# A change to a kernel

A Trainium2 kernel in raw Bass. Each change is traced through the code before it is run; then its result is given, and at the end why.

## The inputs

From the reference program:

~~~python
kernel_name = 'mk_gps_d1_gnn_r8_5b1157'
~~~

The reference program's inputs, by name, type and shape:

~~~text
x: float32 [1250, 768]
src: int32 [40000]
dst: int32 [40000]
edge_type_3: int32 [40000]
L0_gnn_W1: float32 [3, 768, 768]
L0_gnn_q1: float32 [768, 4]
L0_gnn_k1: float32 [768, 4]
L0_gnn_b1: float32 [768]
L0_gnn_W2: float32 [3, 768, 768]
L0_gnn_q2: float32 [768, 1]
L0_gnn_k2: float32 [768, 1]
L0_gnn_b2: float32 [768]
L0_mix_W_qkv: float32 [768, 2304]
L0_mix_b_qkv: float32 [2304]
L0_mix_W_out: float32 [768, 768]
L0_mix_b_out: float32 [768]
L0_ffn_weight_t: int8 [768, 768]
L0_ffn_bias: float32 [768]
~~~

## The kernel

This version passes the check below. Parts that the changes do not touch are left out, as marked.

~~~python
from contextlib import ExitStack
import concourse.bass as bass
from concourse import mybir
F32 = mybir.dt.float32
F16 = mybir.dt.float16
BF16 = mybir.dt.bfloat16
I32 = mybir.dt.int32
I8 = mybir.dt.int8
U16 = mybir.dt.uint16
ALU = mybir.AluOpType
ACT = mybir.ActivationFunctionType
AX = mybir.AxisListType
ds = bass.ds
P = 128
N = 1250
D = 768
E = 40000
# ... lines 18 to 31 left out
ET = 125
NT = E // ET
# ... lines 34 to 40 left out
BLOCKS = [b for b0, b1 in PARTS for b in range(b0, b1)]
NRG = 4
ROWS = ((0, 4), (4, 8), (8, NB))
# ... lines 44 to 50 stand in the diff
NTAB = 96
GN = GW // WN
NG = ND // GW
# ... lines 54 to 58 left out
PM = 3 * K6
S0 = PRE * PM
SW = 2 * PM
# ... lines 62 to 75 stand in the diff
SPLIT = 16.0
def build(nc, x, src, dst, et, W1, q1, k1, b1, W2, q2, k2, b2, Wqkv, bqkv, Wo, bo, wf, bf, W1t, W2t, out):
    ctx = ExitStack()
    with ctx:
        def sem(name):
            return ctx.enter_context(nc.semaphore(name))
        base = 16512
        used = [base]
        def keep(name, shape, dt, size):
            n = size
            for s in shape[1:]:
                n *= s
            t = nc.alloc_sbuf_tensor_at(name, shape, dt, offset=used[0])
            used[0] += -(-n // 32) * 32
            return t
        def place(name, shape, dt, offset):
            return nc.alloc_sbuf_tensor_at(name, shape, dt, offset=base + KEEP + -(-offset // 32) * 32)
        ident = keep("ident", [P, P], F32, 4)
        ident16 = keep("ident16", [P, P], F16, 2)
# ... lines 95 to 101 stand in the diff
        stat = keep("stat", [P, 2, 2, 6], F32, 4)
        mv = keep("mv", [P, 4, 2], F32, 4)
        rstd = keep("rstd", [P, 4, 1], F32, 4)
        bq_col = keep("bq_col", [P, K6], F32, 4)
        cst = keep("cst", [P, 5 + K6], F32, 4)
        vare = keep("vare", [P, 2, 1], F32, 4)
        fmv = keep("fmv", [P, NDB, 2], F32, 4)
        frstd = keep("frstd", [P, NDB, 1], F32, 4)
        tick = keep("tick", [P, 2], F32, 4)
        ones = keep("ones", [P, P], F32, 4)
        wqk_hi = keep("wqk_hi", [P, K6, 2 * R * H], F16, 2)
# ... lines 113 to 120 stand in the diff
        bsplit = keep("bsplit", [P, 3, K6], BF16, 2)
        ocol = keep("ocol", [P, K6], F32, 4)
        o2col = keep("o2col", [P, K6], F32, 4)
        osplit = keep("osplit", [P, 3, K6], BF16, 2)
        bq1 = keep("bq1", [P, K6], F32, 4)
        nbq = keep("nbq", [P, K6], F32, 4)
        bone = keep("bone", [2 * 3, P], BF16, 2)
        assert used[0] <= base + KEEP, used
# ... lines 129 to 133 left out
        X = place("X", [P, NB, D], F32, 67584)
# ... lines 135 to 157 left out
        sel = place("sel", [2 * R * H, H, WU, R, WN], F32, 195840)
# ... lines 159 to 161 left out
        kbias = place("kbias", [P, 2 * K6], F32, 179456)
        kres = place("kres", [P, 2 * K6], F32, 179520)
        ksplit = place("ksplit", [P, 3, 2 * K6], BF16, 179584)
# ... lines 165 to 176 stand in the diff
        kq2 = place("kq2", [2 * R, NPAD], F32, 82944)
        CT = place("CT", [P, NWN, NB, R, WN], U16, 118464)
        assert 118464 + NWN * QN * 2 <= 194112
# ... lines 180 to 184 left out
        e_int = place("e_int", [P, 3, 3, ET], I32, 129024)
        e_flt = place("e_flt", [P, 3, 3, ET], F32, 133536)
        e_key = place("e_key", [P, 3, ET], F32, 138048)
# ... lines 188 to 199 stand in the diff
        patf = place("patf", [P, QN], F32, 154592)
        qr = place("qr", [32, R * H, WD], F32, 197920)
        mr = place("mr", [32, H, WK], F32, 106752)
# ... lines 203 to 245 left out
        ps = ctx.enter_context(nc.psum_tensor("ps", [P, 8, 512], F32))
# ... lines 247 to 256 left out
        ct_d = scratch("ct_d", (P, NWN, QN), U16)
# ... lines 258 to 320 left out
        e_const = sem("e_const")
        e_tr = sem("e_tr")
        e_row = sem("e_row")
        e_base = sem("e_base")
# ... lines 325 to 331 left out
        oh_rdy = [sem(f"oh_rdy{i}") for i in range(len(UNITS))]
        oh_free = [sem(f"oh_free{i}") for i in range(len(UNITS))]
        ct_cnt = sem("ct_cnt")
        ct_ev = sem("ct_ev")
        ct_out = [sem(f"ct_out{j}") for j in range(2)]
# ... lines 337 to 395 left out
        def weights_free(eng, c):
            if c < C_Q:
                eng.wait_ge(g_done, NB * (c + 1))
            elif c < C_O:
                eng.wait_ge(q_done, 3 * NRG * (c - C_Q + 1))
            else:
                eng.wait_ge(g_done, NB * (c - 1))
        CH = chunks()
        NE = 2 * NB + 2 * R * NB
        def products_of(w):
            return range((S0 + SW * w) // PM, (S0 + SW * (w + 1)) // PM)
# ... lines 407 to 413 stand in the diff
        W_K, W_V, W_S, W_Q = 0, NB, 3 * NB, 3 * NB + 3
        NHQ = 2 * K6
# ... lines 416 to 422 stand in the diff
        def store_xr(sp, m, i, j):
            r, h0 = m // 2, m % 2 * 2
            sp.dma_start(xr_d[h0:h0 + 2, r, ds(i, 1), :, :].rearrange("h o p n -> p (o h) n"),
                         ev[j][:, :].rearrange("p (h n) -> p h n", h=2)).then_inc(ev_out[j], 16)
        CH2 = [W2[r, :, c * CW:(c + 1) * CW].rearrange("(k p) n -> p k n", p=P) for r in range(R) for c in range(2)]
        C_Q, C_O, C_X = 4, 6, 8
# ... lines 429 to 448 left out
        def load_table(sp, i):
            sp.dma_start(qbc[i % 2][:, :, :], tq_d[:, i % R * H + i // R, :].unsqueeze(0).to_broadcast([P, 2, ND])).then_inc(qb_in[i % 2], 16)
# ... lines 451 to 460 left out
        def store_h(sp, h, parts=(0, 1)):
# ... lines 462 to 490 left out
        def _(sp):
            for p in range(NB // 2 - 1):
                sp.dma_start(X[:, 2 * p:2 * p + 2, :], x[2 * p * P:(2 * p + 2) * P, :].rearrange("(b p) d -> p b d", p=P)).then_inc(x_in[p], 16)
# ... lines 494 to 496 left out
            sp.dma_start(X[:, NB - 2, :], x[(NB - 2) * P:(NB - 1) * P, :]).then_inc(x_in[NB // 2 - 1], 16)
            sp.wait_ge(consts_done, 1)
            sp.dma_start(X[0:TAIL, NB - 1, :], x[(NB - 1) * P:N, :]).then_inc(x_in[NB // 2 - 1], 16)
            for a, arr in enumerate((src, dst, et)):
                rows = arr.rearrange("(t e) -> t e", e=ET)
                sp.dma_start(e_int[:, 0:2, a, :], rows[0:2 * P, :].rearrange("(c p) e -> p c e", p=P)).then_inc(e_in, 16)
                sp.dma_start(e_int[0:NT - 2 * P, 2, a, :], rows[2 * P:NT, :]).then_inc(e_in, 16)
# ... lines 504 to 664 left out
            for u in range(WU):
                for r in range(R):
                    sp.dma_start(kbc2[u * KN + r * WN:u * KN + (r + 1) * WN, :],
                                 kq2_d[R + r, 0:ND].unsqueeze(0).to_broadcast([WN, ND])).then_inc(k2_in, 16)
            sp.dma_start(qr2[0:NW, :, :], kq2_d[0:R, 0:ND].rearrange("a (w d) -> w a d", d=WD)).then_inc(q2_in, 16)
            def weights_piece2(m, k):
                sp.dma_start(wst[m % 2][:, ds(k, 1), :], CH2[m][:, ds(k, 1), :]).then_inc(w_in[m % 2], 16)
            for m in range(2 * R):
# ... lines 673 to 679 left out
                def block_pair(m, ii):
                    if M2_0 <= m < M2_0 + 3:
                        for jw in range(2):
                            w = 2 * (NB // 2 * (m - M2_0) + ii) + jw
                            sp.wait_ge(mk2_step, 2 * w + 1)
                            sp.dma_start(mb2[jw][0:WK, :], mb_d[ds(w, 1), :, :].rearrange("o p n -> (o p) n")).then_inc(mb_in[jw], 16)
# ... lines 686 to 690 left out
                    if m == M2_0 + 3:
                        for u in range(2):
                            b = 2 * ii + u
                            sp.dma_start(x2[0][:, ds(b, 1), 0:2 * D], x2_d[0, ds(b, 1), :, :].rearrange("b p n -> p b n")).then_inc(x2_in[0], 16)
# ... lines 695 to 736 left out
        def _(pool):
            pool.memset(X[:, NB - 1, :], 0.0).then_inc(consts_done, 1)
# ... lines 739 to 742 left out
            pool.memset(cst[:, 2:3], 128.0 - MAGIC)
            pool.memset(cst[:, 4 + K6:5 + K6], -128.0)
            pool.memset(cst[:, 4:4 + K6], 0.0)
            pool.memset(cst[:, 3:4], -BIG).then_inc(consts_done, 1)
            pool.wait_ge(consts_done, 2)
            pool.affine_select(out=ident[:, :], in_=ident[:, :], compare_op=ALU.not_equal, fill=1.0, base=0,
# ... lines 749 to 772 stand in the diff
            def rstd_part(j, n, mean_var, out, rows=P, factor=1.0):
                pool.wait_ge(mv_done, n + 1)
                if factor == 1.0:
                    pool.tensor_tensor(vare[0:rows, j, :], mean_var[0:rows, 1:2], cst[0:rows, 0:1], ALU.add).then_inc(vare_done, 1)
                else:
                    pool.tensor_scalar(vare[0:rows, j, :], mean_var[0:rows, 1:2], 1e-5, factor ** -2, ALU.add, ALU.mult).then_inc(vare_done, 1)
                pool.wait_ge(vare_done, n + 1)
                pool.tensor_tensor(out[0:rows, :], vare[0:rows, j, :], cst[0:rows, 1:2], ALU.pow).then_inc(rstd_done, 1)
            def bias_parts():
# ... lines 782 to 785 left out
                pool.tensor_tensor(kres[:, :], kbias[:, :], ksplit[:, 0, :], ALU.subtract).then_inc(ob_step, 1)
# ... lines 787 to 789 left out
                pool.tensor_tensor(kbias[:, :], kres[:, :], ksplit[:, 1, :], ALU.subtract).then_inc(ob_step, 1)
# ... lines 791 to 793 left out
            for n in range(NB):
# ... lines 795 to 798 left out
                pool.tensor_tensor(nmr[:, j, :], cst[:, 4:5], mv[:, j, 0:1], ALU.subtract).then_inc(nmr_done, 1)
                rstd_part(n % 2, n, mv[:, j, :], rstd[:, j, :])
                pool.wait_ge(rstd_done, n + 1)
# ... lines 802 to 823 stand in the diff
            pool.wait_ge(qk_ready, 64)
            pool.tensor_scalar(qkn[:, :, :, :], qkn[:, :, :, :], SPLIT, None, ALU.mult).then_inc(qk_ready, 1)
            pool.tensor_scalar(qkn2[:, :, :], qkn2[:, :, :], SPLIT, None, ALU.mult).then_inc(qk_ready, 1)
# ... lines 827 to 830 left out
            pool.tensor_tensor(qk[:, :, 1, :].rearrange("p k (t h) -> p k t h", t=2), qkn[:, :, :, :], qk[:, :, 0, :].rearrange("p k (t h) -> p k t h", t=2), ALU.subtract).then_inc(qk_ready, 1)
            pool.tensor_tensor(qk2[:, :, 1, :], qkn2[:, :, :], qk2[:, :, 0, :], ALU.subtract).then_inc(qk_ready, 1)
            pool.wait_ge(bias_in, 64)
            pool.tensor_tensor(ocol[:, :], ocol[:, :], o2col[:, :], ALU.add).then_inc(ob_step, 1)
            pool.tensor_tensor(bq1[:, :], bq_col[:, :], ones[:, 0:K6], ALU.add)
            pool.tensor_tensor(nbq[:, :], cst[:, 4:4 + K6], bq_col[:, :], ALU.subtract).then_inc(bq_done, 1)
# ... lines 837 to 840 left out
            pool.tensor_tensor(o2col[:, :], ocol[:, :], osplit[:, 0, :], ALU.subtract).then_inc(ob_step, 1)
# ... lines 842 to 844 left out
            pool.tensor_tensor(ocol[:, :], o2col[:, :], osplit[:, 1, :], ALU.subtract).then_inc(ob_step, 1)
# ... lines 846 to 849 left out
            pool.tensor_tensor(bres[:, :], bcol[:, :], bsplit[:, 0, :], ALU.subtract).then_inc(bf_step, 1)
# ... lines 851 to 853 left out
            pool.tensor_tensor(bcol[:, :], bres[:, :], bsplit[:, 1, :], ALU.subtract).then_inc(bf_step, 1)
# ... lines 855 to 858 left out
            pool.wait_ge(ct_ev, NWP + 1)
            pool.memset(sel[:, :, :, :, :], 0.0).then_inc(sel_done, 1)
            pool.wait_ge(sel_done, 1)
            for h in range(H):
                for u in range(WU):
                    last = pool.affine_select(out=sel[:, h, u, :, :], in_=sel[:, h, u, :, :], compare_op=ALU.not_equal, fill=1.0, base=-(R * H + h),
                                              pattern=[[-H, R], [0, WN]], channel_multiplier=1)
# ... lines 866 to 886 left out
            def p_low(g, r, ss):
                for j in range(2):
# ... lines 889 to 891 left out
                    pool.tensor_tensor(pl2[j][:, 0:GW], p2[j][:, :], ph2[j][:, 0:GW], ALU.subtract).then_inc(plo_done, 1)
# ... lines 893 to 909 left out
        def _(act):
            def w_hi_part(c):
# ... lines 912 to 914 left out
                act.activation(w_hi[c % 2][:, :, :], wst[c % 2][:, :, :], ACT.Copy).then_inc(w_hi_done, 1)
            def normalise(p):
                for n in (2 * p, 2 * p + 1):
                    act.wait_ge(nmr_done, 2 * n + 2)
                    act.activation(xn[n % 2][:, :], X[:, n, :], ACT.Identity, bias=nmr[:, n % 4, :], scale=rstd[:, n % 4, :]).then_inc(ln_done, 1)
            def high_parts(p):
                for j in range(2):
                    for hf in range(2):
                        i = 2 * p + j
                        act.wait_ge(tr_done, 2 * i + hf + 1)
                        act.activation(xt_hi[:, 3 * hf:3 * hf + 3, i * P:(i + 1) * P],
                                       ps[:, 2 * j + hf, 0:3 * P].rearrange("p (k n) -> p k n", k=3), ACT.Copy).then_inc(th_done, 1)
            act.sem_inc(ct_ev, 1)
            act.sem_inc(ct_out[0], 16)
            act.sem_inc(ct_out[1], 16)
# ... lines 930 to 936 stand in the diff
                act.activation(ev_m[j][:, :], ev_m[j][:, :], ACT.Exp, scale=-1.0).then_inc(kv_e, 1)
            def first_keys(n):
# ... lines 939 to 964 left out
            with act.Fori(0, NB // 2) as ii:
                for j in range(2):
# ... lines 967 to 969 left out
                    keys(n, 6 + j, j)
                    window_out(W_K + 2 * ii + j, 2 * j, cb, j, ii)
# ... lines 972 to 978 stand in the diff
                    for u in range(2):
                        act.wait_ge(g_done, (2 + c) * NB + 2 * ii + u + 1)
                        act.activation(sub(V, 2 * ii + u)[:, 3 * c:3 * c + 3, 0:P], ps[:, 6 + u, 0:CW].rearrange("p (k n) -> p k n", k=3), ACT.Copy).then_inc(g_free, 1)
                        window_out(W_V + 2 * m + u, 2 * u, cb, u, NB // 2 + m)
                w_hi_part(c + 4)
            for k in range(3):
                window_out(W_S + k, 6, cb, k % 2, 3 * NB // 2 + k // 2)
# ... lines 986 to 988 left out
            def wt_high(t):
# ... lines 990 to 992 left out
                act.activation(wt_hi[t % 6][:, :], wt[t % 6][:, :], ACT.Copy, scale=SPLIT).then_inc(wt_hi_done, 1)
# ... lines 994 to 1016 left out
            for i in range(NB):
                for hf in range(2):
                    act.wait_ge(y_tr, 2 * i + hf + 1)
                    act.activation(yt_hi[:, 3 * hf:3 * hf + 3, i * P:(i + 1) * P], ps[:, 2 + hf, 0:3 * P].rearrange("p (k n) -> p k n", k=3),
                                   ACT.Copy).then_inc(y_hi, 1)
                if i == 0:
                    act.activation(wqk_s[:, :, :], ps[:, 4, 0:K6 * 4 * R * H].rearrange("p (k s n) -> p k s n", k=K6, s=2)[:, :, 1, :], ACT.Copy, scale=SPLIT ** -2).then_inc(wqk_step, 1)
                    act.activation(wqk2_s[:, :, :], ps[:, 5, 0:K6 * 4 * R].rearrange("p (k s n) -> p k s n", k=K6, s=2)[:, :, 1, :], ACT.Copy, scale=SPLIT ** -2).then_inc(wqk_step, 1)
                if i == 1:
                    act.wait_ge(wqk_step, 4)
                    act.activation(wqk_hi[:, :, :], wqk_f[:, :, :], ACT.Copy).then_inc(wqk_step, 1)
                    act.activation(wqk2_hi[:, :, :], wqk2_f[:, :, :], ACT.Copy).then_inc(wqk_step, 1)
            for g, (b0, b1) in enumerate(ROWS):
                act.wait_ge(kr_done, g + 1)
                act.activation(kq[:, b0 * P:b1 * P], ps[0:2 * R * H, g, 0:(b1 - b0) * P], ACT.Copy).then_inc(kr_out, 1)
            act.wait_ge(kc_free, 1)
            act.activation(kcol_leak[:, :, :], kcol[:, :, R * H:2 * R * H], ACT.Copy, scale=0.2).then_inc(kl_done, 1)
            act.sem_inc(ev_out[0], 16)
            act.sem_inc(ev_out[1], 16)
            def node_values(n):
# ... lines 1037 to 1039 left out
                act.activation(kbc[0:WK, h, :].rearrange("p (q n) -> p q n", q=3), ps[0:WK, b:b + 3, 0:ND // 3], ACT.Copy).then_inc(kb_done, 1)
            node_values(0)
            node_values(1)
            def xr_part(n):
                if n % NB == 0 and n == 2 * NB:
                    act.wait_ge(g_free, 6 * NB + 2)
                if n >= 2 * NB:
                    act.wait_ge(ev_out[n % 2], 16 * ((n - 2 * NB) // 2) + 16)
                    act.wait_ge(g_done, 4 * NB + n + 1)
                    act.activation(ev[n % 2][:, :], ps[:, 6 + n % 2, 0:CW], ACT.Copy).then_inc(g_free, 1)
# ... lines 1050 to 1103 left out
            def head_sums(h):
                if h >= 1:
                    act.wait_ge(hf_done, 2 * h)
                for q, (b0, b1) in enumerate(PARTS):
                    act.wait_ge(mm_done, (h + 1) * R * NB + (2 if h < H - 1 else q + 1))
                    bank = bank_of(h, b0)
# ... lines 1110 to 1203 left out
            for g in range(NG):
                for r in range(R):
# ... lines 1206 to 1208 left out
                    else:
                        for ss in range(NB // 2):
                            exponentials2(g, r, ss)
                            if 1 <= ss <= 3:
                                act.wait_ge(wf_in, 16)
                                k2 = slice(2 * ss - 2, 2 * ss)
                                act.activation(wf16[:, k2, :], wf8[:, k2, :].bitcast(I8), ACT.Copy).then_inc(wf_done, 1)
# ... lines 1216 to 1226 left out
        def _(dve):
# ... lines 1228 to 1232 left out
            def tables(k):
                if k == 0:
# ... lines 1235 to 1239 left out
                    dve.scalar_tensor_tensor(e_key[0:rest, 2, :], e_flt[0:rest, 2, 1, :], 3.0, e_flt[0:rest, 2, 2, :], ALU.mult, ALU.add).then_inc(e_step, 1)
# ... lines 1241 to 1251 left out
                elif k == 1:
# ... lines 1253 to 1260 left out
                    for rows, c in edges:
                        last = dve.tensor_scalar(e_blk[0:rows, c, :], e_blk[0:rows, c, :], MAGIC, float(A_STEP), ALU.subtract, ALU.mult)
                    last.then_inc(blk_done, 1)
                    dve.wait_ge(blk_done, 3)
                    for rows, c in edges:
                        dve.tensor_tensor(e_code[0:rows, c, :], e_blk[0:rows, c, :], e_key[0:rows, c, :], ALU.add)
                        last = dve.scalar_tensor_tensor(e_lo[0:rows, c, :], e_blk[0:rows, c, :], -float(P) / A_STEP, e_flt[0:rows, c, 0, :], ALU.mult, ALU.add)
                    last.then_inc(blk_done, 1)
                    dve.wait_ge(consts_done, 5)
# ... lines 1270 to 1308 stand in the diff
                dve.wait_ge(st_done, 2 * n + 2)
                dve.memset(tick[:, j:j + 1], 0.0)
                dve.bn_aggr(mean_var[0:rows, :], stat[0:rows, j, :, :].rearrange("p a b -> p (a b)")).then_inc(mv_done, 1)
            def lo_half(i, j, hf):
                dve.wait_ge(th_done, 2 * i + hf + 1)
                dve.tensor_tensor(xt_lo[:, 3 * hf:3 * hf + 3, ds(i * P, P)],
                                  ps[:, 2 * j + hf, 0:3 * P].rearrange("p (k n) -> p k n", k=3),
                                  xt_hi[:, 3 * hf:3 * hf + 3, ds(i * P, P)], ALU.subtract).then_inc(tl_done, 1)
# ... lines 1317 to 1326 left out
            for i in range(len(UNITS)):
                dve.sem_inc(oh_free[i], 1)
            dve.sem_inc(cw_free, RR - 1)
            def one_hots(count, first):
                with dve.Fori(0, count) as jj:
                    n1 = dve.snap(first + jj + 1)
                    o = dve.snap(n1 & (RR - 1), min_val=0, max_val=RR - 1)
                    dve.wait_ge(cw_done, n1)
# ... lines 1335 to 1342 stand in the diff
                dve.wait_ge(w_hi_done, c + 1)
                dve.wait_ge(w_lo_done, c)
                if c >= 2:
                    weights_free(dve, c - 2)
                dve.tensor_tensor(w_lo[c % 2][:, :, :], wst[c % 2][:, :, :], w_hi[c % 2][:, :, :], ALU.subtract).then_inc(w_lo_done, 1)
            def count_part(w):
                one_hots(*window(dve, w))
            def k_part(c, n, bank, j, k_block):
                dve.wait_ge(kv_e, n + 1)
                dve.scalar_tensor_tensor(k_block[:, c * CW:(c + 1) * CW], ps[:, bank, 0:CW], 0.0, ev_m[j][:, :], ALU.max, ALU.add).then_inc(kv_out, 1)
# ... lines 1353 to 1375 left out
            first_key(5)
            w_lo_part(1)
            first_key(6)
# ... lines 1379 to 1385 stand in the diff
            for i0, i1 in ((0, 1), (1, NB // 2)):
                with dve.Fori(i0, i1) as ii:
# ... lines 1388 to 1413 left out
            def wt_low(t, k):
                dve.wait_ge(wt_hi_done, t + 1)
                dve.scalar_tensor_tensor(wt_lo[k][:, :], wt[k][:, :], SPLIT, wt_hi[k][:, :], ALU.mult, ALU.subtract).then_inc(wt_lo_done, 1)
            def query_out(n):
                g, q = n % NRG, n // NRG
                dve.wait_ge(q_ee, n + 1)
                dve.scalar_tensor_tensor(QF[:, q, g * RG:(g + 1) * RG], ps[:, g, 0:RG], bq1[:, q:q + 1], q_m[g][:, :],
                                         ALU.add, ALU.max).then_inc(q_out, 1)
            dve.wait_ge(bq_done, 1)
            for h in range(NHQ):
                count_part(W_Q + h)
                if h == 0:
                    dve.wait_ge(ct_out[0], 16 * (3 * NB // 2 + 2) + 16)
                    dve.wait_ge(ct_out[1], 16 * (3 * NB // 2 + 1) + 16)
# ... lines 1428 to 1454 left out
            for i in range(NB):
                if i + 1 < NB:
                    normalised(i + 1)
                for hf in range(2):
                    dve.wait_ge(y_hi, 2 * i + hf + 1)
                    dve.tensor_tensor(yt_lo[:, 3 * hf:3 * hf + 3, i * P:(i + 1) * P], ps[:, 2 + hf, 0:3 * P].rearrange("p (k n) -> p k n", k=3),
                                      yt_hi[:, 3 * hf:3 * hf + 3, i * P:(i + 1) * P], ALU.subtract).then_inc(y_lo, 1)
                if i == 0:
                    dve.wait_ge(wqk_step, 2)
                    dve.scalar_tensor_tensor(wqk_f[:, :, :], ps[:, 4, 0:K6 * 4 * R * H].rearrange("p (k s n) -> p k s n", k=K6, s=2)[:, :, 0, :], SPLIT ** -2,
                                             wqk_s[:, :, :], ALU.mult, ALU.add).then_inc(wqk_step, 1)
                    dve.scalar_tensor_tensor(wqk2_f[:, :, :], ps[:, 5, 0:K6 * 4 * R].rearrange("p (k s n) -> p k s n", k=K6, s=2)[:, :, 0, :], SPLIT ** -2,
                                             wqk2_s[:, :, :], ALU.mult, ALU.add).then_inc(wqk_step, 1)
# ... lines 1468 to 1665 left out
            def group_out(g, blocks=(0, 1)):
                dve.wait_ge(mm_done, H * R * NB + (g + 1) * R * NB + 2)
                for b in blocks:
                    k = 8 * g + 4 * b
                    bank = 4 * (g % 2) + 2 * b
# ... lines 1671 to 1674 left out
                    dve.tensor_scalar(oz[b][0:DB, 0:1], ps[0:DB, bank + 1, CW:CW + 1], 1e-30, None, ALU.max).then_inc(o_step, 1)
# ... lines 1676 to 1678 left out
                    for hf in range(2):
                        dve.scalar_tensor_tensor(y[0:DB, hf * CW:(hf + 1) * CW], ps[0:DB, bank + hf, 0:CW], oz[b][0:DB, 1:2],
                                                 ac[b][0:DB, hf * CW:(hf + 1) * CW], ALU.mult, ALU.add).then_inc(o_step, 1)
# ... lines 1682 to 1684 left out
            def quantise(b):
# ... lines 1686 to 1689 left out
                dve.tensor_scalar(fn[j][0:DB, :], fx[0:DB, b, :], fmv[0:DB, b, 0:1], frstd[0:DB, b, :], ALU.subtract, ALU.mult).then_inc(f_step, 1)
                dve.wait_ge(f_step, 2 * b + 1)
                dve.tensor_scalar(fn[j][0:DB, :], fn[j][0:DB, :], MAGIC, MAGIC + 127.0, ALU.add, ALU.min).then_inc(f_step, 1)
# ... lines 1693 to 1718 left out
            def block_out(b):
                dve.wait_ge(f_mm, b + 1)
                for hf in range(2):
                    cols = slice(hf * CW, (hf + 1) * CW)
                    dve.scalar_tensor_tensor(fx[0:DB, b, cols], ps[0:DB, 4 + 2 * (b % 2) + hf, 0:CW], 0.02 * 0.01, fx[0:DB, b, cols],
                                             ALU.mult, ALU.add).then_inc(f_out, 1)
# ... lines 1725 to 1729 left out
        def _(pe):
            pe.wait_ge(consts_done, 4)
            def table_rows():
                pe.wait_ge(e_step, 4)
                pe.wait_ge(blk_done, 4)
                for c, rows in enumerate((P, P, NT - 2 * P)):
                    o = slice(c * P, c * P + rows)
                    pe.transpose(ps[0:ET, 0, o], e_code[0:rows, c, :], ident[0:rows, 0:rows])
                    pe.transpose(ps[0:ET, 1, o], e_lo[0:rows, c, :], ident[0:rows, 0:rows])
                    for m in range(2):
# ... lines 1740 to 1749 stand in the diff
                    pe.wait_ge(ln_done, i + 1)
                    for hf in range(2):
                        if p >= 1:
                            pe.wait_ge(tl_done, 2 * i + hf + 1)
                        for k in range(3):
                            last = pe.transpose(ps[:, 2 * j + hf, k * P:(k + 1) * P], xn[j][:, (3 * hf + k) * P:(3 * hf + k + 1) * P], ident[:, :])
                        last.then_inc(tr_done, 1)
            def product(c, t_hi, t_lo, i, bank, bias=False):
# ... lines 1758 to 1773 left out
            def count_window(w, bank, count, first):
                pe.wait_ge(ct_ev, w + 1)
                for u in range(2):
                    pe.matmul(ps[:, bank + u, 0:2], ident16[:, :], zrow[:, 0:2], start=True, stop=False, skip_group_check=True)
                with pe.Fori(0, count) as jj:
                    n1 = pe.snap(first + jj + 1)
# ... lines 1780 to 1786 stand in the diff
            pe.wait_ge(w_lo_done, 1)
            first_product(0)
# ... lines 1789 to 1796 left out
            pe.wait_ge(e_row, 1)
            pair_transposes(3)
            first_product(5)
# ... lines 1800 to 1811 stand in the diff
                    pe.wait_ge(kv_out, 2 * NB + 1)
                with pe.Fori(0, NB // 2) as ii:
# ... lines 1814 to 1851 left out
            pe.wait_ge(ct_ev, W_S + 1)
            def query_part(n):
                g, q = n % NRG, n // NRG
                cc, fb = C_Q + q // 3, q % 3
                if n % (3 * NRG) == 0:
                    pe.wait_ge(w_lo_done, cc + 1)
# ... lines 1858 to 1891 left out
            def weighted(i):
                if i == 1:
                    pe.wait_ge(ct_ev, NWP + 1)
# ... lines 1895 to 2031 left out
            for m in range(2 * R):
                cc = C_2 + m
# ... lines 2034 to 2044 left out
            def unit_products2(g, r, s, j, first):
# ... lines 2046 to 2048 left out
                for b in range(2):
                    bank = 4 * (g % 2) + 2 * b
# ... lines 2051 to 2138 left out
~~~

## The check

Each version is built for the chip and then run in the instruction-level simulator with its race detector on. The run must end, and the outputs must be finite and agree with the reference within bounds. A version can fail by a data race, a semaphore race, a deadlock, NaN or inf, wrong values, a read of memory that it has not written, or a refusal by the build. The simulator fills memory that was never written with NaN and refuses most reads of bytes that still belong to an earlier tile.

## Change 1, to the kernel above

~~~diff
--- before.py
+++ after.py
@@ -44,7 +44,7 @@
 RG = NPAD // NRG
 BIG = -1e30
 GW = 2 * DB
-WN = 14
+WN = 7
 NWN = ND // WN
 KN = WN * R
 QN = NB * KN
@@ -62,14 +62,16 @@
 S1 = S0 + SW * NW
 LO_AT = (3, 8, 13, 18, 23, 28)
 CT_EARLY = 7
-TT = 5
-TG = 2 * TT
-UNITS = ((0, 4), (4, 7), (7, 10))
+TT = 3
+GW4 = 4
+TG = GW4 * TT
+UNITS = ((0, 4), (4, 8), (8, 12))
 RR = 4
 NTP = NT + 8
-MAXG = 2 * -(-NT // TT) - 1
+MAXG = GW4 * -(-NT // TT) - GW4 + 1
 WU = WD // WN
-NWP = NWN // 2
+NWP = NWN // GW4
+NQ = NTAB // GW4
 AW = P + 2
 A_STEP = 4096
 MAGIC = 12582912.0
@@ -95,7 +97,6 @@
         identb = keep("identb", [P, P], BF16, 2)
         pat = keep("pat", [P, QN], U16, 2)
         iota_l = keep("iota_l", [P, P], F16, 2)
-        neg_w = keep("neg_w", [P, NWN], F32, 4)
         kcol = keep("kcol", [P, NB, 2 * R * H], F32, 4)
         kcol_leak = keep("kcol_leak", [P, NB, R * H], F32, 4)
         mkt = keep("mkt", [P, H, NW], F32, 4)
@@ -113,8 +114,7 @@
         wqk_lo = keep("wqk_lo", [P, K6, 2 * R * H], F16, 2)
         wqk2_hi = keep("wqk2_hi", [P, K6, 2 * R], F16, 2)
         wqk2_lo = keep("wqk2_lo", [P, K6, 2 * R], F16, 2)
-        codeT = keep("codeT", [P, NTP], F32, 4)
-        sloT = keep("sloT", [P, NTP], F32, 4)
+        cs = keep("cs", [P, 2, NTP], F32, 4)
         zrow = keep("zrow", [P, 8], F16, 2)
         bcol = keep("bcol", [P, K6], F32, 4)
         bres = keep("bres", [P, K6], F32, 4)
@@ -165,12 +165,12 @@
         orow = place("orow", [3, D], BF16, 69120)
         one3 = place("one3", [3, P], BF16, 85824)
         oh_q = place("oh_q", [P, TG, QN], F16, 190720)
-        oh_p = place("oh_p", [P, TG, P], F16, 199136)
-        cb = [place(f"cb{j}", [P, 2 * QN], U16, 185344 + 1696 * j) for j in range(2)]
-        cc_ = [place(f"cc{j}", [P, 2 * QN], U16, 141312 + 1696 * j) for j in range(2)]
-        cw = place("cw", [P, RR, TG], F32, 173056)
-        sw = place("sw", [P, RR, TG], F32, 173248)
-        tabrow = place("tabrow", [1, NTAB], I32, 173440)
+        oh_p = place("oh_p", [P, TG, P], F16, 195776)
+        cb = [place(f"cb{j}", [P, GW4 * QN], U16, 185344 + 1696 * j) for j in range(2)]
+        cc_ = [place(f"cc{j}", [P, GW4 * QN], U16, 141312 + 1696 * j) for j in range(2)]
+        cw = place("cw", [P, RR, 2, TG], F32, 173056)
+        tabrow = place("tabrow", [1, NTAB + 2 * NQ], I32, 173440)
+        neg_w = place("neg_w", [P, NWN, 2], F32, 174016)
         ev = [place(f"ev{j}", [P, CW], F32, 67584 + 1536 * j) for j in range(2)]
         ev2 = [place(f"ev2_{j}", [P, 2, CW], F16, 67584 + 1536 * j) for j in range(2)]
         hn = [place(f"hn{j}", [P, NDB, CW], F32, 72288 + 15360 * j) for j in range(2)]
@@ -188,12 +188,13 @@
         tmm = place("tmm", [P, 3, 2], F32, 139552)
         tbc = place("tbc", [P, 3, 2, NTAB], F32, 139584)
         srow = place("srow", [NTAB, 2, NT], F32, 141920)
-        wlo = place("wlo", [NTAB, 2], F32, 144480)
+        wlo = place("wlo", [NTAB, 2, 2], F32, 144480)
         tix = place("tix", [NTAB, 2, NT], F32, 144512)
         ovl = place("ovl", [NTAB, NT], F32, 147072)
         wrk = place("wrk", [NTAB, NT], F32, 148352)
-        tab = place("tab", [NTAB, 8], F32, 149632)
-        ltri = place("ltri", [NTAB, 2, NTAB // 2], F32, 149696)
+        tab = place("tab", [NTAB, 2, 8], F32, 149632)
+        ltri = place("ltri", [NTAB, 2, NQ], F32, 149696)
+        wrk2 = place("wrk2", [NTAB, NT], F32, 138048)
         e_blk = place("e_blk", [P, 3, ET], F32, 150080)
         e_code = place("e_code", [P, 3, ET], F32, 151584)
         e_lo = place("e_lo", [P, 3, ET], F32, 153088)
@@ -407,7 +408,7 @@
         def mask_bank(w):
             return 4 if w % 2 else 1
         def window(eng, w):
-            word = eng.value_load(tabrow[0:1, ds(w + NTAB // 2, 1)], min_val=1, max_val=(NWP * MAXG << 16) + MAXG)
+            word = eng.value_load(tabrow[0:1, ds(w + NTAB, 1)], min_val=1, max_val=(NWP * MAXG << 16) + MAXG)
             count = eng.snap(word & 65535, min_val=1, max_val=MAXG)
             first = eng.snap(word >> 16, min_val=0, max_val=NWP * MAXG)
             return count, first
@@ -416,7 +417,7 @@
         assert W_Q + NHQ == NWP and WT_TILES == K6 * K6
         def store_window(sp, w, stage, u):
             sp.wait_ge(ct_ev, w + 2)
-            sp.dma_start(ct_d[:, ds(2 * w, 2), :].rearrange("p o n -> p (o n)"), stage[u][:, :]).then_inc(ct_out[u], 16)
+            sp.dma_start(ct_d[:, ds(GW4 * w, GW4), :].rearrange("p o n -> p (o n)"), stage[u][:, :]).then_inc(ct_out[u], 16)
         def load_windows(sp, w0, w1, which):
             sp.dma_start(CT[:, WU * w0:WU * w1, :, :, :].rearrange("p w a r d -> p (w a r d)"),
                          ct_d[:, WU * w0:WU * w1, :].rearrange("p w n -> p (w n)")).then_inc(ct_in[which], 16)
@@ -749,24 +750,25 @@
                                pattern=[[-1, P]], channel_multiplier=1).then_inc(consts_done, 1)
             pool.wait_ge(consts_done, 3)
             pool.tensor_copy(ident16[:, :], ident[:, :]).then_inc(consts_done, 1)
-            pool.iota(wlo[:, :], [[KN - 1, 2]], base=0, channel_multiplier=KN, allow_small_or_imprecise_dtypes=True)
+            pool.iota(wlo[:, :, :], [[KN * NTAB, 2], [KN - 1, 2]], base=0, channel_multiplier=KN, allow_small_or_imprecise_dtypes=True)
             pool.iota(tix[:, 0, :], [[1, NT]], base=1, channel_multiplier=0, allow_small_or_imprecise_dtypes=True)
             pool.iota(tix[:, 1, :], [[1, NT]], base=1000, channel_multiplier=0, allow_small_or_imprecise_dtypes=True)
-            pool.memset(codeT[:, NT:NTP], -1e4)
-            pool.memset(sloT[:, NT:NTP], 0.0)
+            pool.memset(cs[:, 0, NT:NTP], -1e4)
+            pool.memset(cs[:, 1, NT:NTP], 0.0)
             pool.memset(zrow[:, :], 0.0)
             pool.memset(bone[:, :], 8.0)
-            pool.affine_select(out=ltri[:, 0, :], in_=ones[0:NTAB, 0:NTAB // 2], compare_op=ALU.is_gt, fill=0.0, base=2,
-                               pattern=[[2, NTAB // 2]], channel_multiplier=-1)
-            pool.affine_select(out=ltri[:, 1, :], in_=ones[0:NTAB, 0:NTAB // 2], compare_op=ALU.is_gt, fill=0.0, base=0,
-                               pattern=[[2, NTAB // 2]], channel_multiplier=-1).then_inc(e_const, 1)
+            pool.affine_select(out=ltri[:, 0, :], in_=ones[0:NTAB, 0:NQ], compare_op=ALU.is_gt, fill=0.0, base=GW4,
+                               pattern=[[GW4, NQ]], channel_multiplier=-1)
+            pool.affine_select(out=ltri[:, 1, :], in_=ones[0:NTAB, 0:NQ], compare_op=ALU.is_gt, fill=0.0, base=0,
+                               pattern=[[GW4, NQ]], channel_multiplier=-1).then_inc(e_const, 1)
             pool.wait_ge(e_const, 1)
             pool.affine_select(out=ltri[:, 0, :], in_=ltri[:, 0, :], compare_op=ALU.is_ge, fill=0.0, base=0,
-                               pattern=[[-2, NTAB // 2]], channel_multiplier=1).then_inc(e_const, 1)
+                               pattern=[[-GW4, NQ]], channel_multiplier=1).then_inc(e_const, 1)
             pool.iota(patf[:, :].rearrange("p (a r d) -> p a r d", a=NB, r=R), [[A_STEP, NB], [1, R], [R, WN]], base=0, channel_multiplier=0,
                       allow_small_or_imprecise_dtypes=True)
             pool.iota(iota_l[:, :], [[1, P]], base=0, channel_multiplier=0, allow_small_or_imprecise_dtypes=True)
-            pool.iota(neg_w[:, :], [[-KN, NWN]], base=0, channel_multiplier=0, allow_small_or_imprecise_dtypes=True)
+            pool.iota(neg_w[:, :, 0], [[-KN, NWN]], base=0, channel_multiplier=0, allow_small_or_imprecise_dtypes=True)
+            pool.memset(neg_w[:, :, 1], 0.0)
             pool.wait_ge(e_const, 2)
             pool.affine_select(out=bone[:, :], in_=bone[:, :], compare_op=ALU.is_gt, fill=4992.0, base=-2, pattern=[[0, P]], channel_multiplier=1)
             pool.tensor_copy(identb[:, :], ident[:, :]).then_inc(consts_done, 1)
@@ -802,22 +804,21 @@
                 pool.wait_ge(nmr_done, 2 * n + 1)
                 pool.tensor_tensor(nmr[:, j, :], nmr[:, j, :], rstd[:, j, :], ALU.mult).then_inc(nmr_done, 1)
             def codes_of(w):
-                tiles = pool.value_load(tabrow[0:1, ds(w, 1)], min_val=0, max_val=(NT - 1 << 16) + NT - 1)
+                pairs = [pool.value_load(tabrow[0:1, ds(2 * w + u, 1)], min_val=0, max_val=(NT - 1 << 16) + NT - 1) for u in range(2)]
                 count, first = window(pool, w)
-                tile0 = (pool.snap(tiles & 65535, min_val=0, max_val=NT - 1), pool.snap(tiles >> 16, min_val=0, max_val=NT - 1))
+                tile0 = [pool.snap(t, min_val=0, max_val=NT - 1) for tiles in pairs for t in (tiles & 65535, tiles >> 16)]
                 with pool.Fori(0, count) as jj:
                     n1 = pool.snap(first + jj + 1)
                     o = pool.snap(n1 & (RR - 1), min_val=0, max_val=RR - 1)
                     pool.wait_ge(cw_free, n1)
-                    for u in range(2):
+                    for u in range(GW4):
                         t = pool.snap(tile0[u] + TT * jj)
                         t = pool.snap(NT + (t - NT) * (t < NT))
                         t = nc.s_assert_within(t, 0, NT, skip_runtime_bounds_check_because="a tile past the last is held at NT")
-                        pool.tensor_tensor(cw[0:ET, ds(o, 1), TT * u:TT * u + TT].rearrange("p o n -> p (o n)"), codeT[0:ET, ds(t, TT)],
-                                           neg_w[0:ET, ds(2 * w + u, 1)].to_broadcast([ET, TT]), ALU.add)
-                        last = pool.tensor_copy(sw[0:ET, ds(o, 1), TT * u:TT * u + TT].rearrange("p o n -> p (o n)"), sloT[0:ET, ds(t, TT)])
+                        last = pool.tensor_tensor(cw[0:ET, ds(o, 1), :, TT * u:TT * u + TT].rearrange("p o s n -> p (o s) n"), cs[0:ET, :, ds(t, TT)],
+                                                  neg_w[0:ET, ds(GW4 * w + u, 1), :].rearrange("p o s -> p (o s)").unsqueeze(2).to_broadcast([ET, 2, TT]), ALU.add)
                     last.then_inc(cw_done, 1)
-            pool.wait_ge(e_row, 7)
+            pool.wait_ge(e_row, 11)
             pool.memset(V[:, :, :, P:P + 1].rearrange("p b k o -> p (b k) o"), 1.0).then_inc(consts_done, 1)
             with pool.Fori(0, W_V + 8) as w:
                 codes_of(w)
@@ -930,7 +931,7 @@
             def window_out(w, bank, stage, u, stored):
                 act.wait_ge(ct_cnt, w + 1)
                 act.wait_ge(ct_out[u], 16 * stored + 16)
-                act.activation(stage[u][:, :].rearrange("p (q n) -> p q n", q=2), ps[:, bank:bank + 2, 0:QN], ACT.Copy).then_inc(ct_ev, 1)
+                act.activation(stage[u][:, :].rearrange("p (q n) -> p q n", q=2), ps[:, bank:bank + 2, 0:2 * QN], ACT.Copy).then_inc(ct_ev, 1)
             def keys(n, bank, j):
                 act.activation(ev_m[j][:, :], ps[:, bank, 0:CW], ACT.Relu, scale=-1.0).then_inc(kv_m, 1)
                 act.wait_ge(kv_m, n + 1)
@@ -972,7 +973,7 @@
             w_hi_part(3)
             act.wait_ge(kv_out, 2 * NB + 2)
             act.sem_inc(g_free, 1)
-            act.wait_ge(e_row, 7)
+            act.wait_ge(e_row, 11)
             for c in range(2):
                 with act.Fori(0, NB // 2) as ii:
                     m = c * (NB // 2) + ii
@@ -1270,39 +1271,40 @@
                     dve.tensor_copy(pat[:, :], patf[:, :]).then_inc(pat_done, 1)
                 elif k == 2:
                     dve.wait_ge(e_tr, 1)
-                    dve.tensor_copy(codeT[0:ET, 0:NT], ps[0:ET, 0, 0:NT])
-                    dve.tensor_copy(sloT[0:ET, 0:NT], ps[0:ET, 1, 0:NT])
+                    dve.tensor_copy(cs[0:ET, 0, 0:NT], ps[0:ET, 0, 0:NT])
+                    dve.tensor_copy(cs[0:ET, 1, 0:NT], ps[0:ET, 1, 0:NT])
                     dve.tensor_copy(srow[:, 0, :], ps[0:NTAB, 2, 0:NT])
                     dve.tensor_copy(srow[:, 1, :], ps[0:NTAB, 3, 0:NT]).then_inc(e_row, 1)
                 elif k == 3:
                     dve.wait_ge(e_const, 2)
                     dve.wait_ge(e_row, 1)
-                    dve.tensor_scalar(wrk[:, :], srow[:, 0, :], wlo[:, 1:2], None, ALU.is_le).then_inc(e_row, 1)
-                    dve.wait_ge(e_row, 2)
-                    dve.scalar_tensor_tensor(ovl[:, :], srow[:, 1, :], wlo[:, 0:1], wrk[:, :], ALU.is_ge, ALU.mult).then_inc(e_row, 1)
-                    dve.wait_ge(e_row, 3)
-                    dve.scalar_tensor_tensor(srow[:, 0, :], ovl[:, :], -1000.0, tix[:, 1, :], ALU.mult, ALU.add)
-                    dve.tensor_tensor(srow[:, 1, :], ovl[:, :], tix[:, 0, :], ALU.mult).then_inc(e_row, 1)
-                    dve.wait_ge(e_row, 4)
-                    dve.tensor_reduce(tab[:, 3:4], srow[:, 0, :], AX.X, ALU.min)
-                    dve.tensor_reduce(tab[:, 4:5], srow[:, 1, :], AX.X, ALU.max).then_inc(e_row, 1)
+                    for g in range(2):
+                        dve.tensor_scalar(wrk[:, :], srow[:, 0, :], wlo[:, g, 1:2], None, ALU.is_le).then_inc(e_row, 1)
+                        dve.wait_ge(e_row, 4 * g + 2)
+                        dve.scalar_tensor_tensor(ovl[:, :], srow[:, 1, :], wlo[:, g, 0:1], wrk[:, :], ALU.is_ge, ALU.mult).then_inc(e_row, 1)
+                        dve.wait_ge(e_row, 4 * g + 3)
+                        dve.scalar_tensor_tensor(wrk[:, :], ovl[:, :], -1000.0, tix[:, 1, :], ALU.mult, ALU.add)
+                        dve.tensor_tensor(wrk2[:, :], ovl[:, :], tix[:, 0, :], ALU.mult).then_inc(e_row, 1)
+                        dve.wait_ge(e_row, 4 * g + 4)
+                        dve.tensor_reduce(tab[:, g, 3:4], wrk[:, :], AX.X, ALU.min)
+                        dve.tensor_reduce(tab[:, g, 4:5], wrk2[:, :], AX.X, ALU.max).then_inc(e_row, 1)
                 elif k == 4:
-                    dve.wait_ge(e_row, 5)
-                    dve.tensor_scalar(tab[:, 0:1], tab[:, 3:4], float(NT - 1), None, ALU.min).then_inc(e_base, 1)
+                    dve.wait_ge(e_row, 9)
+                    dve.tensor_scalar(tab[:, :, 0:1], tab[:, :, 3:4], float(NT - 1), None, ALU.min).then_inc(e_base, 1)
                     dve.wait_ge(e_base, 1)
-                    dve.tensor_tensor(tab[:, 5:6], tab[:, 4:5], tab[:, 0:1], ALU.subtract).then_inc(e_base, 1)
+                    dve.tensor_tensor(tab[:, :, 5:6], tab[:, :, 4:5], tab[:, :, 0:1], ALU.subtract).then_inc(e_base, 1)
                     dve.wait_ge(e_base, 2)
-                    dve.tensor_scalar(tab[:, 6:7], tab[:, 5:6], 1.0, float(TT // 2), ALU.max, ALU.add).then_inc(e_base, 1)
+                    dve.tensor_scalar(tab[:, :, 6:7], tab[:, :, 5:6], 1.0, float(TT // 2), ALU.max, ALU.add).then_inc(e_base, 1)
                     dve.wait_ge(e_base, 3)
-                    dve.tensor_scalar(tab[:, 7:8], tab[:, 6:7], 1.0 / TT, MAGIC, ALU.mult, ALU.add).then_inc(e_base, 1)
+                    dve.tensor_scalar(tab[:, :, 7:8], tab[:, :, 6:7], 1.0 / TT, MAGIC, ALU.mult, ALU.add).then_inc(e_base, 1)
                     dve.wait_ge(e_base, 4)
-                    dve.tensor_scalar(tab[:, 1:2], tab[:, 7:8], MAGIC, 0.5, ALU.subtract, ALU.subtract).then_inc(e_row, 1)
+                    dve.tensor_scalar(tab[:, :, 1:2], tab[:, :, 7:8], MAGIC, (GW4 - 1) / GW4, ALU.subtract, ALU.subtract).then_inc(e_row, 1)
                 elif k == 5:
                     dve.wait_ge(e_tr, 2)
-                    dve.wait_ge(e_row, 6)
-                    dve.tensor_copy(tabrow[:, 0:NTAB // 2].bitcast(U16), ps[0:1, 0, 0:NTAB])
-                    dve.tensor_copy(tabrow[:, NTAB // 2:NTAB].bitcast(U16).rearrange("o (w c) -> o w c", c=2),
-                                    ps[0:1, 0, NTAB:2 * NTAB].rearrange("o (c w) -> o w c", c=2)).then_inc(e_row, 1)
+                    dve.wait_ge(e_row, 10)
+                    dve.tensor_copy(tabrow[:, 0:NTAB].bitcast(U16), ps[0:1, 0, 0:2 * NTAB])
+                    dve.tensor_copy(tabrow[:, NTAB:NTAB + 2 * NQ].bitcast(U16).rearrange("o (h w c) -> o h w c", h=2, c=2),
+                                    ps[0:1, 0, 2 * NTAB:2 * NTAB + 4 * NQ].rearrange("o (h c w) -> o h w c", h=2, c=2)).then_inc(e_row, 1)
             def row_stats(src, j, n, mean_var, rows=P):
                 for hf in range(2):
                     dve.bn_stats(stat[0:rows, j, hf, :], src[0:rows, hf * CW:(hf + 1) * CW]).then_inc(st_done, 1)
@@ -1335,8 +1337,8 @@
                     for i in range(len(UNITS)):
                         dve.wait_ge(oh_free[i], n1)
                         for k in range(*UNITS[i]):
-                            a = dve.tensor_scalar(oh_q[0:ET, k, :], pat[0:ET, :], cw[0:ET, ds(o, 1), k:k + 1].rearrange("p o n -> p (o n)"), None, ALU.is_equal)
-                            b = dve.tensor_scalar(oh_p[0:ET, k, :], iota_l[0:ET, :], sw[0:ET, ds(o, 1), k:k + 1].rearrange("p o n -> p (o n)"), None, ALU.is_equal)
+                            a = dve.tensor_scalar(oh_q[0:ET, k, :], pat[0:ET, :], cw[0:ET, ds(o, 1), 0, k:k + 1].rearrange("p o n -> p (o n)"), None, ALU.is_equal)
+                            b = dve.tensor_scalar(oh_p[0:ET, k, :], iota_l[0:ET, :], cw[0:ET, ds(o, 1), 1, k:k + 1].rearrange("p o n -> p (o n)"), None, ALU.is_equal)
                         b.then_inc(oh_rdy[i], 1)
                     a.then_inc(cw_free, 1)
             def w_lo_part(c):
@@ -1379,7 +1381,7 @@
             pair_low(4)
             dve.wait_ge(pat_done, 1)
             first_key(7)
-            dve.wait_ge(e_row, 7)
+            dve.wait_ge(e_row, 11)
             count_part(0)
             for n in range(8, NB):
                 first_key(n)
@@ -1740,10 +1742,14 @@
                         last = pe.transpose(ps[0:NTAB, 2 + m, o], tbc[0:rows, c, m, :], ident[0:rows, 0:rows])
                 last.then_inc(e_tr, 1)
             def table_sums():
-                pe.wait_ge(e_row, 6)
+                pe.wait_ge(e_row, 10)
                 pe.wait_ge(e_const, 2)
-                pe.matmul(ps[0:1, 0, 0:NTAB], tab[:, 0:1], ident[0:NTAB, 0:NTAB], start=True, stop=False, skip_group_check=True)
-                pe.matmul(ps[0:1, 0, NTAB:2 * NTAB], tab[:, 1:2], ltri[:, :, :].rearrange("p c w -> p (c w)"), start=False, stop=True, skip_group_check=True).then_inc(e_tr, 1)
+                for g in range(2):
+                    pe.matmul(ps[0:1, 0, g * NTAB:(g + 1) * NTAB], tab[:, g, 0:1], ident[0:NTAB, 0:NTAB], start=(g == 0), stop=False, skip_group_check=True)
+                    o = 2 * NTAB + 2 * NQ * g
+                    pe.matmul(ps[0:1, 0, o:o + 2 * NQ], tab[:, g, 1:2], ltri[:, :, :].rearrange("p c w -> p (c w)"), start=False, stop=False, skip_group_check=True)
+                o = 2 * NTAB + 3 * NQ
+                pe.matmul(ps[0:1, 0, o:o + NQ], tab[:, 0, 1:2], ones[0:NTAB, 0:NQ], start=False, stop=True, skip_group_check=True).then_inc(e_tr, 1)
             def pair_transposes(p):
                 for j in range(2):
                     i = 2 * p + j
@@ -1780,7 +1786,7 @@
                     for i in range(len(UNITS)):
                         pe.wait_ge(oh_rdy[i], n1)
                         for k in range(*UNITS[i]):
-                            last = pe.matmul(ps[:, bank + k // TT, 0:QN], oh_p[0:ET, k, :], oh_q[0:ET, k, :], start=False, stop=False, skip_group_check=True)
+                            last = pe.matmul(ps[:, bank + k // (2 * TT), k // TT % 2 * QN:(k // TT % 2 + 1) * QN], oh_p[0:ET, k, :], oh_q[0:ET, k, :], start=False, stop=False, skip_group_check=True)
                         last.then_inc(oh_free[i], 1)
                 pe.matmul(ps[:, bank + 1, 0:2], ident16[:, :], zrow[:, 0:2], start=False, stop=True, skip_group_check=True).then_inc(ct_cnt, 1)
             pair_transposes(0)
@@ -1800,12 +1806,12 @@
             pe.wait_ge(tl_done, 2 * 8 + 4)
             table_sums()
             first_product(6)
-            pe.wait_ge(e_row, 7)
+            pe.wait_ge(e_row, 11)
             pair_transposes(4)
             first_product(7)
             first_product(8)
             first_product(9)
-            pe.wait_ge(e_row, 7)
+            pe.wait_ge(e_row, 11)
             for c in range(1, 4):
                 pe.wait_ge(w_lo_done, c + 1)
                 if c == 2:
~~~

### Trace

1. The diff, in order.
- WN 14→7. This moves NWN, KN, QN, GN and WU.
- TT 5→3, GW4=4, TG=12, three UNITS of four, new MAXG, NWP=NWN//4, NQ=24.
- `neg_w` leaves the kept area and gains a pair axis. `codeT`/`sloT` become `cs`, and `cw`/`sw` become one `cw`.
- `oh_p`, `tabrow`, `wlo`, `tab`, `ltri` are resized, `cb` and `cc_` are now written with GW4, and `wrk2` is new at 138048.
- `window` reads `tabrow` at w+96. `store_window` stores four windows.
- Pool: iotas, selects, `codes_of`, and the `e_row` wait 7→11.
- ACT: `window_out` evicts 2*QN columns per bank, and the `e_row` wait changes.
- DVE: tables k=2..5, the `one_hots` operands, and the `e_row` wait.
- PE: `table_sums`, the count matmul's columns, and the waits.

2. Sizes. The passing code asserts W_Q+NHQ=NWP, which is 3*10+3+12=45. So NWN was 90 and ND is 1260. Now NWN=180 and 180//4=45, so the assert holds. KN=21 and QN=210. The `CT` assert gives 118464+180*210*2=194064, below 194112. The largest key span is 21*180=3780, below A_STEP 4096.

3. Bytes of the printed places.
- `oh_q` is 12*210*2=5040 and ends at 195760. `oh_p` starts at 195776 and ends at 198848, below its old end of 201696.
- `cb` and `cc_` are 1680 against a pitch of 1696.
- `cw` is 4*2*12*4=384, ending at 173440. `tabrow` is 144*4=576, ending at 174016. `neg_w` is 1440, ending at 175456.
- `wlo` is 16, `tab` is 64 and ends at 149696, and `ltri` is 192.
- The span 173824..175456 is newly used. Apart from `tabrow` and `neg_w` themselves, the only printed place that lies over it is `CT` (118464..194064), and the left-out placements cannot be checked. The kept area shrinks.

4. Does `wrk2` at 138048 clobber live `e_key`? It is 1280 bytes against `e_key`'s 1500, and `tmm` starts at 139552. The last printed `e_key` reader is DVE's `e_code` add. PE waits `blk_done` 4 before `e_tr`, and DVE waits `e_tr` before k=2 and k=3. `wrk2` is written by the `tensor_tensor` before the reduce that reads it, with the wait 4g+4 between. Closed for printed readers.

5. `e_row` count. k=2 gives 1. For g=0: 2, 3, 4, 5. For g=1: 6 (wait 6), 7 (wait 7), 8 (wait 8), 9. k=4 waits 9 and its last increment gives 10. PE and k=5 wait 10, and k=5 gives 11, which Pool, ACT, DVE and PE wait for. Every increment is DVE's, so no wait can be met by a different producer.

6. Is `wrk` raced between g=0 and g=1? The min reduce of g=0 reads `wrk`, the max reduce reads `wrk2`, then the g=1 `tensor_scalar` writes `wrk` with no wait on 5. That is a write after a read on one engine, with a whole instruction between. The Trainium skill's VectorE page has the next op start only once the pipe has emptied, and warns of read-after-write, not of this direction. The earlier write of `wrk` was waited for at 4. `ovl` is rewritten after wait 6, and `srow` is no longer overwritten, as the second trip needs. Some doubt about the detector stays.

7. Table values. `wlo[p,g]` is 21*(96g+p), and 20 more. tab3 is the first overlapping tile; if none overlaps it is at least 1000 and clamps to 319. tab6 = max(n,1)+1, scaled by 1/3 and rounded: n=1 gives 0.67→1, n=3 gives 1.33→1, n=4 gives 1.67→2. That is the ceiling. Each entry then loses 0.75, so four entries sum to Σc−3. This is at least max c because every c≥1. The largest is 4*107−3=425, which equals MAXG. First is at most 45*425=19125 and fits 16 bits.

8. `ltri`. Part 0 keeps 4q≤p<4q+4 and part 1 keeps p<4q. In `table_sums`, g=0 writes columns 0..95 and 192..239, and g=1 writes 96..191 and 240..287. The last matmul adds group 0's total to 264..287, which are exactly group 1's prefixes. Only the first matmul has start=True, so later ones overwrite clear columns and the last adds. DVE copies 0..191 into words 0..95, so window v is half v%2 of word v//2. It reads `(h c w)` into `(h w c)`, giving word 96+24h+w with count low and first high. That matches `window`.

9. `codes_of`. Words 2w and 2w+1 give tiles for 4w..4w+3 in list order. For w=0, u=0..3 use windows 0..3; for w=44 they use 176..179, inside NWN. Tile 319 reads 319..321, and the hold at 320 reads 320..322, below NTP=328. The pad code of −1e4 never equals a non-negative `pat`. Output, `cs` slice and broadcast are all [125,2,3]. The (o s) merge has strides 24=2*12. Adding 0.0 to the lo row is exact. `neg_w` slot 1 is memset ahead of `identb`'s increment to `consts_done` 5, which DVE waits for before the tables that lead to `e_row` 11.

10. Could Pool overwrite `cw` while the last `b` reads it, since `cw_free` comes from `a`? `cw_free` starts at 3. Writing round 5 needs 5, so round 2's `a` has completed, and it sits behind all of round 1's reads on DVE's in-order queue. Slot 1 is therefore free. The same one-round slack holds for every later round.

11. Count matmul. k=0..2 go to bank, columns 0..209; k=3..5 to 210..419; k=6..8 to bank+1, columns 0..209; k=9..11 to 210..419. That agrees with `TT*u` and stays under 512 columns. The start=True dummy clears each bank's bits, and every round writes all 420 columns. `window_out` copies 2×420 into 840 elements, and the store covers four windows of 210. Unit boundaries 4, 8, 12 cover every k, and PE waits each unit's `oh_rdy` first.

12. Consumers. `kbc2` rows run u, r, d with WN=7, and `sel` uses the same order, so 126 rows stay 126. `k2_in` now collects WU*R=18 DMAs. Its wait is left out, so whether it scales with WU is undecided here. `sel` still waits for `ct_ev` NWP+1 before overwriting the one-hot area. The new `ones` operand in `table_sums` is read behind `e_const` 2, whose selects themselves read `ones`.

13. Weighing. No printed line yields a fault. Residual risks are the left-out placements near 173824..175456, the left-out consumer waits, and a detector stricter than expected on `wrk`. The riskiest new access is the g=1 write of `wrk` behind g=0's reduces, closed by VectorE's start-after-drain order. The forecast is a pass.

Verdict before the run: it passes the check (chance of passing: 77 in 100).

### Result

The version failed with a data race.

~~~text
RaceCondition: Single-core race (core 0)
WRITE(wrk_186) without proper synchronization with prior op READ(wrk_186) which is DVE instruction #93, but this WRITE is only synchronized with DVE instructions through #92.
Prior Instruction I-5400 : DVE TensorReduce wait:S[e_row]>=4 out=[dt.float32@tab_187_set+3:[[16, 96], [1, 1]]] in=[dt.float32@wrk_186_set:[[320, 96], [1, 320]]] op=AluOpType.min axis=AxisListType.X 
Current Instruction I-5402 : DVE TensorScalarPtr out=[dt.float32@wrk_186_set:[[320, 96], [1, 320]]] in=[dt.float32@srow_182_set:[[640, 96], [1, 320]], dt.float32@wlo_183_set+3:[[4, 96], [1, 1]]] op0=AluOpType.is_le reverse0=False op1=AluOpType.bypass reverse1=False apply_transpose=False is_tensor_scalar_addr=False is_scalar_tensor_tensor=False is_tensor_tensor_scan=False negate_second_output=False  update:S[e_row]++1
~~~

## Trying a fix

Step 6 names this hazard and wrongly closes it. READ #93 is the g=0 min reduce of `wrk`; the g=1 `tensor_scalar` is ordered only through #92, by `e_row` 4. The max reduce behind #93 gives 5, so the second trip must wait for 5 first.

~~~diff
--- before.py
+++ after.py
@@ -1278,6 +1278,6 @@
                 elif k == 3:
                     dve.wait_ge(e_const, 2)
-                    dve.wait_ge(e_row, 1)
                     for g in range(2):
+                        dve.wait_ge(e_row, 4 * g + 1)
                         dve.tensor_scalar(wrk[:, :], srow[:, 0, :], wlo[:, g, 1:2], None, ALU.is_le).then_inc(e_row, 1)
                         dve.wait_ge(e_row, 4 * g + 2)
~~~

The wait is 1 for g=0, as before, and 5 for g=1. The g=0 max reduce gives 5 and follows the min reduce on the same in-order queue, so both reads are covered. Every `e_row` count stays, no increment is added and no deadlock arises, because 5 comes from earlier work. The rest of the change has not yet been run past this point; left-out consumers such as the `k2_in` wait, and left-out placements, could still hide a second fault. Chance of passing: 82 in 100.

The patched version passed the check.

The run confirms the cause: with the wait for 5 at g=1 the race is gone, and no second fault showed in the simulator; the patched version was not run on a chip. The patch cures the fault by ordering the write after both g=0 reduces. It undoes no part of the change and gives up only the issue of the g=1 `tensor_scalar` before the max reduce completes. At g=0 the wait for 1 is the old one.

## Why change 1 failed

The rule comes from the message: here a DVE write must be synchronised past the prior DVE read, even on the same engine. Before the change `wrk` was written once and both reduces read `srow`, so no rewrite of `wrk` needed such an order.

A chip would likely be unharmed (not run). The Trainium skill's TensorE page calls DVE's queue strict FIFO, and its VectorE page measures a missing wait as harmful for read-after-write, removed by one intervening DVE op. Here the max reduce intervenes. Those measurements are of the other direction, so this is an inference. If it holds, the patch supplies the order that the check demands and changes no result on a chip.

The trace in hindsight. Step 6 reached the exact pair, the min reduce's read of `wrk` and the g=1 `tensor_scalar` write "with no wait on 5", then closed it. It assumed that VectorE's pipeline flush counts as an order for the checker. It took the page's statement that the next op does not start until the pipe empties, set the read-after-write warning aside as another direction, and left out the same page's qualification that a next op that is not held starts earlier.

The printed code showed the checker's standard: waits of DVE on its own `e_row` stand between the dependent operations in this block. Step 5 listed the waits 6, 7 and 8 for g=1 and never asked why 5 had none. Step 13 repeated the false closure for what it called the riskiest new access, so its "No printed line yields a fault" is false too. Its "detector stricter than expected on `wrk`" was the actual outcome, ranked as residual. Its other residual risks, the left-out placements and consumer waits, did not show when the patched version passed. The arithmetic of steps 2, 3, 7 and 11 holds.

To carry over. When straight-line code becomes a loop that reuses a scratch buffer, list the last reader of the previous trip on each engine and check that a semaphore wait, or for a reader on the writing engine itself a wait or an explicit drain, covers it before the first write of the next trip, even on one engine. Engine order and pipeline flush did not satisfy this race detector.
